# A change to a kernel

A Trainium2 kernel in raw Bass. Each change is traced through the code before it is run; then its result is given, and at the end why.

## The inputs

From the reference program:

~~~python
kernel_name = 'mk_flamingo_gated_d1_seqx_r4_393fa5'
~~~

The reference program's inputs, by name, type and shape:

~~~text
x: float32 [32, 128, 256]
ctx_1024: float32 [32, 128, 256]
mask_1x1xSxS2_bf1: bool [1, 1, 128, 128]
g_xattn: float32 [1]
g_ffn: float32 [1]
L0_xattn_wq: float32 [256, 256]
L0_xattn_wk: float32 [256, 256]
L0_xattn_wv: float32 [256, 256]
L0_xattn_wo: float32 [256, 256]
L0_xattn_wb1: float32 [64, 1]
L0_xattn_wb2: float32 [256, 64]
L0_xattn_wg1: float32 [64, 16]
L0_xattn_wg2: float32 [16, 64]
L0_ffn_router_w: float32 [256, 8]
L0_ffn_w1: float32 [8, 256, 512]
L0_ffn_w2: float32 [8, 512, 256]
~~~

## The kernel

This version passes the check below. Parts that the changes do not touch are left out, as marked.

~~~python
import math
import concourse.bass as bass
from concourse import mybir
from concourse.alu_op_type import AluOpType as ALU
F32 = mybir.dt.float32
BF16 = mybir.dt.bfloat16
U32 = mybir.dt.uint32
U8 = mybir.dt.uint8
ACT = mybir.ActivationFunctionType
AX = mybir.AxisListType
B, S, D = 32, 128, 256
H, DH = 16, 16
P = 128
T = 4
G = B // T
GT = T * S
KC = D // P
# ... lines 18 to 29 left out
NEG = -float(2.0 ** 100)
N_CONTEXT = 512
E, F = 8, 512
FC = F // P
TOK = B * S
REGION = TOK + P
TILES = 72
SPARE = TILES - 2 * TOK // P
TB = 4
RESULTS = TOK + TB * P
PW = D + 4
PAD_ROWS = E * REGION
A_USES = 20
EPS = 1e-5
# ... lines 44 to 51 stand in the diff
    ctx_t = ctxT.rearrange("(c p) t -> p c t", p=P)
    out_t = out.rearrange("b s d -> s b d")
    ctx = ExitStack()
    with ctx:
        def sb(name, shape, dt=F32):
            return ctx.enter_context(nc.sbuf_tensor(name, shape, dt))
        def sem(name):
            return ctx.enter_context(nc.semaphore(name))
        kparts_d = nc.dram_tensor("kparts_d", [D, 3, GT], BF16, kind="Internal").ap()
        qparts_d = nc.dram_tensor("qparts_d", [D, 3, GT], BF16, kind="Internal").ap()
        rows_d = nc.dram_tensor("rows_d", [E * REGION + SPARE * P, PW], F32, kind="Internal").ap()
        ffn_d = nc.dram_tensor("ffn_d", [2 * RESULTS, D], F32, kind="Internal").ap()
        xy = sb("xy", [P, B, D])
# ... lines 65 to 72 left out
        before = sb("before", [P, P], BF16)
# ... lines 74 to 76 left out
        gates = sb("gates", [P, 2])
        graw = sb("graw", [P, 2])
        wq_sb, wk_sb, wv_sb, wo_sb = (sb(n, [P, KC, D]) for n in ("wq_sb", "wk_sb", "wv_sb", "wo_sb"))
# ... lines 80 to 84 left out
        wb2_sb = sb("wb2_sb", [HID, D])
        base = sb("base", [P, KC])
        ctxg = sb("ctxg", [P, KC, GT])
        xn = sb("xn", [P, T, D])
# ... lines 89 to 92 left out
        hid = sb("hid", [P, PAIRS, GT])
        rest = sb("rest", [P, GT])
        krest = sb("krest", [P, GT])
        q3 = sb("q3", [P, KC, 3, GT], BF16)
        k3 = sb("k3", [P, KC, 3, GT], BF16)
        v = sb("v", [P, T, H, VWID])
        pT = sb("pT", [P, NQ, QH * P])
        stats = sb("stats", [P, T, 6])
# ... lines 101 to 106 stand in the diff
        m3T = sb("m3T", [MR * H, P], BF16)
        oS = sb("oS", [P, NQ, P])
        rden = sb("rden", [P, H])
        o = sb("o", [P, D])
        turned = sb("turned", [P, 2 * KC, P])
        stats2 = sb("stats2", [P, 6])
        mv2 = sb("mv2", [P, 2])
        rstd2 = sb("rstd2", [P, 1])
        pay = [sb(f"pay{i}", [P, PW]) for i in range(2)]
        dest = [sb(f"dest{i}", [P, 2], U32) for i in range(2)]
        logit = sb("logit", [P, E])
        top = sb("top", [P, E])
        topi = sb("topi", [P, E], U32)
        topf = sb("topf", [P, 2])
        r1 = sb("r1", [P, 4])
# ... lines 122 to 131 stand in the diff
        thr = sb("thr", [P, E, 32])
        ntile = sb("ntile", [P, E])
        ends = sb("ends", [P, E])
        jump = sb("jump", [P, E])
        iotaj = sb("iotaj", [P, TILES])
        past = sb("past", [P, TILES, E])
        jumps = sb("jumps", [P, TILES, E])
        tile_e = sb("tile_e", [P, TILES])
# ... lines 140 to 146 stand in the diff
        xfT = [xnT[:, i, 0:D].rearrange("p (c t) -> p c t", c=KC) for i in range(2)]
        hT = [qT[:, i, :] for i in range(2)]
        w1t = [hid[:, KC * i:KC * (i + 1), :] for i in range(2)]
        ys = [th[:, i // 2, i % 2 * D:(i % 2 + 1) * D] for i in range(TB)]
        ymeta = [sb(f"ymeta{i}", [P, 6]) for i in range(TB)]
        ydest = [sb(f"ydest{i}", [P, 1], U32) for i in range(TB)]
        fin = [[hid[:, 2 * i + s, :] for s in range(2)] for i in range(2)]
        banks = [ctx.enter_context(nc.psum_tensor(f"bank{i}", [P, 512], F32)) for i in range(8)]
        sq_bank, sk_bank, a_bank, o_bank, u_bank = banks[0:2], banks[2:4], banks[4:6], banks[6], banks[7]
        mT_ps = u_bank[0:MR * H, 0:P // 2].bitcast(BF16)
# ... lines 157 to 161 left out
        const_pool, const_dve = sem("pool_constants"), sem("dve_constants")
        gelu_b, base_mm, base_ok = sem("wb1_gelu"), sem("base_product"), sem("base_ready")
        gates_ok = sem("gates_ready")
        ln_var, ln_rstd, xn_ok = sem("ln_variance"), sem("ln_rstd"), sem("xn_ready")
        a_done, a_free = sem("projection_done"), sem("projection_read")
# ... lines 167 to 170 left out
        s_done, max_done = sem("scores_done"), sem("max_done")
        m3_ok, mT_sb, m_in = sem("max_parts"), sem("max_copied"), sem("max_rows_loaded")
        st_done, exp_done, pv_done = sem("shifted_scores_done"), sem("exp_done"), sem("pv_done")
        os_ok, nat_done, o_ok = sem("strips_copied"), sem("strips_transposed"), sem("o_ready")
        turn_done, turn_sb = sem("turned_done"), sem("turned_ready")
        lo_done, lo_read = sem("output_and_logits_done"), sem("output_and_logits_read")
        m_done = sem("max_turned")
        c_done, c_read = sem("counts_done"), sem("counts_read")
# ... lines 179 to 190 stand in the diff
        f_w1 = sem("w1_of_tile")
        f_y, f_ys = sem("tile_product"), sem("tile_scaled")
        f_out = [sem(f"tile_sent_{i}") for i in range(TB)]
        e_in = [sem("result_parts_even"), sem("result_parts_odd")]
        e_add = sem("result_added")
        e_out = sem("result_stored")
        block = ctx.enter_context(nc.Block())
# ... lines 198 to 200 left out
        def _(sp):
# ... lines 202 to 215 left out
            sp.dma_start(xy[:, T:B, :], x_t[:, T:B, :]).then_inc(c_x, 16)
            def store_k(g, first):
                sp.wait_ge(k3_ok, g + 1)
                sp.sem_inc(sp_passed, 1)
                if not first:
# ... lines 221 to 227 left out
            def store_q(g, c, first):
                sp.wait_ge(q3_ok, KC * g + c + 1)
                sp.sem_inc(sp_passed, 1)
                if not first:
# ... lines 232 to 249 left out
            def group(g, par, last):
                n = T * g
                if not last:
                    sp.wait_ge(a_done, A_USES * (g + 1))
# ... lines 254 to 271 left out
            def load_w2(t):
                sp.wait_ge(st_done, NQ * (T * (G - 1) + t + 1))
                cols = slice(D // T * t, D // T * (t + 1))
# ... lines 275 to 277 left out
            with sp.Fori(0, (G - 2) // 2) as gg:
                group(2 * gg + 1, 1, False)
                group(2 * gg + 2, 0, False)
            group(G - 1, 1, True)
            load_w2(2)
            load_w2(3)
            sp.wait_ge(pad_ok, 1)
            for e in range(E):
                row = sp.value_load(padi[0:1, e:e + 1], min_val=0, max_val=E * REGION - P)
                sp.dma_start(rows_d[bass.ds(row, P), :], zrow[:]).then_inc(pad_in, 16)
            sp.wait_ge(table_ok, 1)
            sp.wait_ge(sc[0], 32 * B // 2)
            sp.wait_ge(sc[1], 32 * B // 2)
            sp.wait_ge(pad_in, 16 * E)
            sp.wait_ge(spare_in, 16 * SPARE)
            def load_tile(j, i, first):
                row = sp.value_load(tile_ru[0:1, bass.ds(j, 1)], min_val=0, max_val=E * REGION + (SPARE - 1) * P)
                if not first:
# ... lines 296 to 304 left out
            def load_result(k, i, first):
                if not first:
                    sp.wait_ge(e_add, k - 1)
                    sp.sem_inc(sp_passed, 1)
                for s in range(2):
                    sp.dma_start(fin[i][s].rearrange("p (u d) -> p u d", d=D),
                                 ffn_d[bass.ds(s * RESULTS + k * 2 * P, 2 * P), :].rearrange("(u p) d -> p u d", p=P))\
                        .then_inc(e_in[i], 16)
            def store_result(k):
                sp.wait_ge(e_add, k + 1)
                sp.sem_inc(sp_passed, 1)
                sp.dma_start(out_t[:, bass.ds(2 * k, 2), :], xy[:, bass.ds(2 * k, 2), :]).then_inc(e_out, 16)
# ... lines 317 to 327 left out
        def _(pool):
            nc.gpsimd.memset(ident[:], 0.0).then_inc(const_pool, 1)
            nc.gpsimd.memset(identb[:], 0.0).then_inc(const_pool, 1)
            nc.gpsimd.memset(before[:], 1.0).then_inc(const_pool, 1)
            pool.wait_ge(const_pool, 3)
            for m in (ident, identb):
                nc.gpsimd.affine_select(out=m[:], in_=m[:], compare_op=ALU.not_equal, fill=1.0, base=0,
                                        pattern=[[-1, P]], channel_multiplier=1).then_inc(const_pool, 1)
# ... lines 336 to 356 stand in the diff
            nc.gpsimd.iota(zrow[:, PW - 1:PW], pattern=[[0, 1]], base=TOK, channel_multiplier=1,
                           allow_small_or_imprecise_dtypes=True).then_inc(const_pool, 1)
            pool.wait_ge(const_pool, CONST_POOL)
            for i in range(SPARE):
                pool.dma_start(rows_d[PAD_ROWS + i * P:PAD_ROWS + (i + 1) * P, :], zrow[:]).then_inc(spare_in, 16)
# ... lines 362 to 367 stand in the diff
                pool.wait_ge(a_free, A_USES * g + KC)
                for c in range(KC):
                    w = (3 * KC - 1) * g + 3 * c
                    nc.gpsimd.tensor_tensor(krest[:], kT[:, c, :], k3[:, c, 0, :], ALU.subtract).then_inc(pch, 1)
                    pool.wait_ge(pch, w + 1)
                    pool.sem_inc(pool_passed, 1)
                    nc.gpsimd.tensor_copy(k3[:, c, 1, :], krest[:]).then_inc(pch, 1)
                    pool.wait_ge(pch, w + 2)
                    last = nc.gpsimd.tensor_tensor(k3[:, c, 2, :], krest[:], k3[:, c, 1, :], ALU.subtract)
                    if c < KC - 1:
# ... lines 378 to 406 stand in the diff
            for t in range(T):
# ... lines 408 to 414 stand in the diff
                pool.indirect_dma_start(ffn_d, bass.IndirectOffsetOnAxis(ap=ydest[i][:, 0:1], axis=0),
                                        ys[i], None).then_inc(f_out[i], 16)
            with pool.Fori(0, TILES // TB) as jj:
                for i in range(TB):
                    send_tile(TB * jj + i, i)
        @block.scalar
        def _(act):
            act.dma_start(xy[:, 0:T, :], x_t[:, 0:T, :]).then_inc(c_x0, 16)
            act.wait_ge(c_small, 16 * SMALL)
            nc.scalar.activation(wb1g[:], wb1_sb[:], ACT.Gelu, scale=math.log(N_CONTEXT)).then_inc(gelu_b, 1)
            nc.scalar.activation(gates[:], graw[:], ACT.Tanh).then_inc(gates_ok, 1)
            def evac(g, u, to, func=None):
                act.wait_ge(a_done, A_USES * g + u + 1)
# ... lines 428 to 430 left out
            def stage_k(g, first):
                if not first:
                    act.wait_ge(k3_ok, g)
                    act.wait_ge(kb, 16 * g)
                for c in range(KC):
                    act.wait_ge(a_done, A_USES * g + c + 1)
# ... lines 437 to 440 left out
            def stage_q(g, first):
                for c in range(KC):
                    evac(g, 2 + c, xnT[:, c, :])
                if not first:
# ... lines 445 to 452 left out
            def stage_v(g, ts=range(T)):
                for t in ts:
                    act.wait_ge(a_done, A_USES * g + 16 + t + 1)
                    nc.scalar.activation(v[:, t, :, 0:DH],
                                         a_bank[t % 2][:, 0:D].rearrange("p (h d) -> p h d", d=DH),
                                         ACT.Copy).then_inc(a_free, 1)
# ... lines 459 to 463 left out
            act.wait_ge(const_pool, CONST_POOL)
            stage_v(0)
            def slot(g, t, a, now, old1, old2):
                n = T * g + t
                if old1:
                    act.wait_ge(pv_done, NQ * n)
                    if old2:
                        act.wait_ge(nat_done, n - 1)
                    nc.scalar.activation(oS[:].rearrange("p c q -> p (c q)"), o_bank[:], ACT.Copy).then_inc(os_ok, 1)
                for c in range(NQ):
                    if now:
                        act.wait_ge(st_done, NQ * n + c + 1)
                        if old1:
                            act.wait_ge(pv_done, NQ * (n - 1) + c + 1)
                        nc.scalar.activation(pT[:, c, :], sk_bank[c % 2][:], ACT.Exp).then_inc(exp_done, 1)
                    if c == 1 and (old1 or old2):
                        a0, a1 = 0 if old1 else KC, 2 * KC if old2 else KC
                        act.wait_ge(turn_done, n)
                        nc.scalar.activation(turned[:, a0:a1, :].rearrange("p c t -> p (c t)"),
                                             u_bank[:, a0 * P:a1 * P], ACT.Copy).then_inc(turn_sb, 1)
                if a and t == 0:
                    stage_k(g + 1, False)
                    stage_q(g + 1, False)
                    hidden(g + 1, 6)
                if a and t == 1:
                    hidden(g + 1, 11)
                if a and t == 2:
                    stage_v(g + 1, (0,))
                if a and t == 3:
                    stage_v(g + 1, (2,))
                if old2:
                    act.wait_ge(gap_ok, n - 1)
                    nc.scalar.activation(r1[:, 1:2], r1[:, 0:1], ACT.Exp).then_inc(gap_exp, 1)
                if a and t == 0:
                    gate(g + 1, 0, 6)
                if a and t == 1:
                    gate(g + 1, 1, 11)
                if a and t == 2:
                    stage_v(g + 1, (1,))
                if a and t == 3:
                    stage_v(g + 1, (3,))
            for t in range(T):
                slot(0, t, True, True, t >= 1, t >= 2)
            with act.Fori(1, G - 1) as g:
                for t in range(T):
                    slot(g, t, True, True, True, True)
            act.wait_ge(st_done, NQ * T * (G - 1))
            for e in range(E):
                act.dma_start(w1_sb[:, e, :, :], w1[e, :, :].rearrange("(c p) f -> p c f", p=P)).then_inc(w1_in, 16)
            for t in range(T):
                slot(G - 1, t, False, True, True, True)
            slot(G, 0, False, False, True, True)
            slot(G, 1, False, False, False, True)
            def tile_x(j, i):
                act.wait_ge(f_xt, j + 1)
                nc.scalar.activation(xfT[i].rearrange("p c t -> p (c t)"), banks[i][:, 0:D], ACT.Copy).then_inc(f_xts, 1)
# ... lines 520 to 536 left out
        def _(dve):
            chain = [0, 0]
            def link(ins):
                chain[0] += 1
                ins.then_inc(dch, 1)
                dve.wait_ge(dch, chain[1] + chain[0])
            def layer_norm_stats(g):
                for t in range(T):
                    link(nc.vector.bn_stats(stats[:, t, :], xy[:, T * g + t, :]))
                for t in range(T):
# ... lines 547 to 560 stand in the diff
                    dve.wait_ge(qb, 16 * (KC * g - (KC - 1 - c)))
                link(nc.vector.scalar_tensor_tensor(qT[:, c, :], th[:, c, :], 1.0, qT[:, c, :], ALU.add, ALU.mult))
                link(nc.vector.tensor_scalar(q3[:, c, 0, :], qT[:, c, :], base[:, c:c + 1], None, ALU.mult))
                link(nc.vector.scalar_tensor_tensor(rest[:], qT[:, c, :], base[:, c:c + 1], q3[:, c, 0, :],
                                                    ALU.mult, ALU.subtract))
                link(nc.vector.tensor_copy(q3[:, c, 1, :], rest[:]))
                ins = nc.vector.tensor_tensor(q3[:, c, 2, :], rest[:], q3[:, c, 1, :], ALU.subtract)
                ins.then_inc(q3_ok, 1)
                if c == 0:
                    dve.wait_ge(q3_ok, KC * g + 1)
            def row_max(n, c):
                dve.wait_ge(s_done, NQ * n + c + 1)
                nc.vector.tensor_reduce(m_neg[:, QH * c:QH * (c + 1)],
                                        sq_bank[c % 2][:].rearrange("p (h k) -> p h k", h=QH),
                                        axis=AX.X, op=ALU.max, negate=True).then_inc(max_done, 1)
            def max_parts(n, first):
                dve.wait_ge(max_done, NQ * (n + 1))
                if not first:
                    dve.wait_ge(m_done, n)
                link(nc.vector.tensor_copy(m3[:, 0, :], m_neg[:]))
                link(nc.vector.tensor_tensor(m_rest[:, 0, :], m_neg[:], m3[:, 0, :], ALU.subtract))
                link(nc.vector.tensor_copy(m3[:, 1, :], m_rest[:, 0, :]))
                nc.vector.tensor_tensor(m3[:, 2, :], m_rest[:, 0, :], m3[:, 1, :], ALU.subtract).then_inc(m3_ok, 1)
            def copy_max(n, first):
                dve.wait_ge(m_done, n + 1)
                if not first:
                    dve.wait_ge(m_in, 16 * n)
                nc.vector.tensor_copy(m3T[:], mT_ps).then_inc(mT_sb, 1)
# ... lines 589 to 595 stand in the diff
            link(nc.vector.tensor_scalar(bias_b[:], mask_u[:], -NEG, NEG, ALU.mult, ALU.add))
            link(nc.vector.tensor_reduce(seen[:, 0:1], mask_u[:, 0, :], axis=AX.X, op=ALU.max))
            link(nc.vector.reciprocal(seen[:, 1:2], seen[:, 0:1]))
            link(nc.vector.tensor_tensor(seen[:, 2:3], seen[:, 0:1], seen[:, 1:2], ALU.mult))
            dve.wait_ge(gates_ok, 1)
            nc.vector.tensor_tensor(seen[:, 3:4], seen[:, 2:3], gates[:, 0:1], ALU.mult).then_inc(const_dve, 1)
            dve.wait_ge(base_mm, 1)
            link(nc.vector.tensor_scalar(base[:], o_bank[:, 0:KC], DH ** -0.5, None, ALU.mult))
            q_parts(0, 0, True)
            q_parts(0, 1, True)
            for c in range(NQ):
                row_max(0, c)
            max_parts(0, True)
            copy_max(0, True)
            row_max(1, 0)
# ... lines 611 to 623 stand in the diff
                            dve.wait_ge(turn_done, n - 1)
                        strips = u_bank[:].rearrange("p (h w) -> p h w", w=VWID)
# ... lines 626 to 635 stand in the diff
                        last = nc.vector.scalar_tensor_tensor(xy[:, n - 1, :], u_bank[:, 0:D], seen[:, 3:4],
                                                              xy[:, n - 1, :], ALU.mult, ALU.add)
                    if old2:
                        last = nc.vector.tensor_copy(logit[:], u_bank[:, D:D + E])
                    last.then_inc(lo_read, 1)
                    dve.wait_ge(lo_read, n)
# ... lines 642 to 678 stand in the diff
                nc.vector.tensor_tensor(r1[:, 0:1], top[:, 1:2], top[:, 0:1], ALU.subtract).then_inc(gap_ok, 1)
                link(nc.vector.max_index(topi[:], top[:], logit[:]))
                link(nc.vector.tensor_copy(topf[:], topi[:, 0:2]))
                for s in range(2):
# ... lines 683 to 721 stand in the diff
            for e in range(1, E):
                link(nc.vector.tensor_tensor(ends[:, e:e + 1], ends[:, e - 1:e], ntile[:, e:e + 1], ALU.add))
            link(nc.vector.tensor_scalar(jump[:], ntile[:], -float(P), float(REGION), ALU.mult, ALU.add))
            link(nc.vector.tensor_tensor(past[:], iotaj[:].unsqueeze(2).to_broadcast([P, TILES, E]),
                                         ends[:].unsqueeze(1).to_broadcast([P, TILES, E]), ALU.is_ge))
            link(nc.vector.tensor_tensor(jumps[:], past[:], jump[:].unsqueeze(1).to_broadcast([P, TILES, E]), ALU.mult))
            link(nc.vector.tensor_reduce(tile_e[:], past[:], axis=AX.X, op=ALU.add))
            link(nc.vector.tensor_scalar(tile_e[:], tile_e[:], float(E - 1), None, ALU.min))
            link(nc.vector.tensor_reduce(tile_r[:], jumps[:], axis=AX.X, op=ALU.add))
            link(nc.vector.scalar_tensor_tensor(tile_r[:], iotaj[:], float(P), tile_r[:], ALU.mult, ALU.add))
# ... lines 732 to 734 left out
            def tile_w1(j, i, first):
                e = dve.value_load(tile_eu[0:1, bass.ds(j, 1)], min_val=0, max_val=E - 1)
                if not first:
# ... lines 738 to 740 left out
            def tile_meta(j, i, jj, first):
                dve.wait_ge(f_in[i], 16 * (jj + 1))
                if not first:
                    dve.wait_ge(f_out[i], 16 * jj)
                m, row = ymeta[i], xf[i]
                w_first, w_second, e_first, tok = (row[:, D + k:D + k + 1] for k in range(4))
                nc.vector.tensor_tensor(m[:, 0:1], tile_e[:, bass.ds(j, 1)], e_first, ALU.is_equal)
                nc.vector.tensor_scalar(m[:, 4:5], tok, float(TOK), float(i * P), ALU.is_ge, ALU.mult)
                link(nc.vector.tensor_tensor(m[:, 1:2], w_first, w_second, ALU.subtract))
                nc.vector.tensor_scalar(m[:, 3:4], m[:, 0:1], -float(RESULTS), float(RESULTS), ALU.mult, ALU.add)
                nc.vector.tensor_tensor(m[:, 5:6], m[:, 4:5], tok, ALU.add)
                link(nc.vector.scalar_tensor_tensor(m[:, 2:3], m[:, 1:2], m[:, 0:1], w_second, ALU.mult, ALU.add))
                link(nc.vector.tensor_tensor(ydest[i][:], m[:, 3:4], m[:, 5:6], ALU.add))
            def tiles(jj, base_, first, last):
                chain[:] = [0, base_]
                for i in range(TB):
# ... lines 757 to 759 left out
                    if not last or i < TB - 1:
                        tile_meta(j + 1, (i + 1) % TB, jj + (i + 1) // TB, first and i < TB - 1)
                    dve.wait_ge(f_y, j + 1)
                    nc.vector.tensor_scalar(ys[i], banks[6 + i % 2][:, 0:D], ymeta[i][:, 2:3], None, ALU.mult).then_inc(f_ys, 1)
# ... lines 764 to 773 left out
            def result(k, i, kk):
                dve.wait_ge(e_in[i], 32 * (kk + 1))
                y2 = xy[:, bass.ds(2 * k, 2), :].rearrange("p u d -> p (u d)")
                nc.vector.tensor_tensor(y2, y2, fin[i][0], ALU.add).then_inc(dch, 1)
                dve.wait_ge(dch, links1 + k + 1)
                nc.vector.tensor_tensor(y2, y2, fin[i][1], ALU.add).then_inc(e_add, 1)
# ... lines 780 to 785 left out
        def _(pe):
            def use(g, u):
                if not isinstance(g, int) or A_USES * g + u >= 2:
                    pe.wait_ge(a_free, A_USES * g + u - 1)
                return a_bank[u % 2]
            def stage_k(g):
                pe.wait_ge(ctx_in, 16 * (g + 1))
                for m in range(KC):
# ... lines 794 to 797 left out
                    last.then_inc(a_done, 1)
            def stage_q(g):
                pe.wait_ge(xn_ok, g + 1)
                for c in range(KC):
                    bank = use(g, 2 + c)
                    for t in range(T):
                        last = nc.tensor.transpose(bank[:, t * P:(t + 1) * P], xn[:, t, c * P:(c + 1) * P], ident[:])
                    last.then_inc(a_done, 1)
                pe.wait_ge(a_free, A_USES * g + 4)
                for m in range(KC):
# ... lines 808 to 811 left out
                    last.then_inc(a_done, 1)
            def hidden(g, c, u, pairs):
                pe.wait_ge(a_free, A_USES * g + 6)
                for p in pairs:
                    bank = use(g, u + p)
                    nc.tensor.matmul(bank[:], g1_sb[:, p, :], qT[:, c, :], start=True, stop=True).then_inc(a_done, 1)
# ... lines 818 to 820 left out
            def gate(g, u):
                bank = use(g, u + PAIRS)
                for p in range(PAIRS):
                    pe.wait_ge(a_free, A_USES * g + u + p + 1)
                    last = nc.tensor.matmul(bank[2 * DH * p:2 * DH * (p + 1), :], g2_sb[:], hid[:, p, :],
                                            start=True, stop=True)
                last.then_inc(a_done, 1)
            def stage_v(g, ts=range(T)):
                for t in ts:
                    bank = use(g, 16 + t)
                    for c in range(KC):
                        last = nc.tensor.matmul(bank[:, 0:D], ctxg[:, c, t * P:(t + 1) * P], wv_sb[:, c, :],
                                                start=c == 0, stop=c == KC - 1)
                    last.then_inc(a_done, 1)
            def bias(bank, side):
                nc.tensor.matmul(bank[:], identb[:], bias_b[:, side, :].unsqueeze(1).to_broadcast([P, QH, P]),
                                 start=True, stop=False)
            def scores(n, g, par, t, c):
                if not isinstance(n, int) or NQ * n + c >= 2:
# ... lines 840 to 851 left out
            def shifted(n, par, t, c):
                if not isinstance(n, int) or NQ * n + c >= 2:
# ... lines 854 to 863 left out
            def values(n, t, c, old1):
                pe.wait_ge(exp_done, NQ * n + c + 1)
                if c == 0 and old1:
# ... lines 867 to 871 left out
            def max_rows(n):
                pe.wait_ge(m3_ok, n + 1)
                pe.sem_inc(pe_passed, 1)
# ... lines 875 to 881 left out
            pe.wait_ge(const_pool, CONST_POOL)
# ... lines 883 to 887 left out
            stage_v(0)
# ... lines 889 to 895 left out
            def bank_read(n, now):
                if now:
                    pe.wait_ge(mT_sb, n + 1)
                if not isinstance(n, int) or n >= 3:
                    pe.wait_ge(c_read, n - 2)
# ... lines 901 to 903 left out
            def slot(g, par, t, a, now, nxt, nxt2, old1, old2):
                n = T * g + t
                for c in range(NQ):
                    if nxt and c < NQ - 2:
                        scores_of(g, par, t, 1, c + 2)
                    if now:
                        shifted(n, par, t, c)
                        if c:
                            values(n, t, c - 1, old1)
                    if c == 0 and old1:
                        pe.wait_ge(os_ok, n)
                        bank_read(n, now)
                        for k in range(NQ):
                            last = nc.tensor.transpose(u_bank[:, k * P:(k + 1) * P], oS[:, k, :], ident[:])
                        last.then_inc(nat_done, 1)
                    if c == 1 and (old1 or old2):
                        if old1:
# ... lines 921 to 923 left out
                        if old2:
                            pe.wait_ge(x2_ok, n - 1)
                        for k in range(2 * KC):
                            of = (o, pay[t % 2])[k // KC]
                            if (old1, old2)[k // KC]:
                                last = nc.tensor.transpose(u_bank[:, k * P:(k + 1) * P], of[:, k % KC * P:(k % KC + 1) * P],
                                                           ident[:])
                        last.then_inc(turn_done, 1)
                if old1 or old2:
                    pe.wait_ge(turn_sb, n)
                    for k in range(KC):
                        if old1:
                            last = nc.tensor.matmul(u_bank[:, 0:D], turned[:, k, :], wo_sb[:, k, :],
                                                    start=k == 0, stop=k == KC - 1)
                    for k in range(KC):
                        if old2:
                            last = nc.tensor.matmul(u_bank[:, D:D + E], turned[:, KC + k, :], wr_sb[:, k, :],
                                                    start=k == 0, stop=k == KC - 1)
                    last.then_inc(lo_done, 1)
                if now:
                    values(n, t, NQ - 1, old1)
                if a and t == 0:
                    stage_k(g + 1)
                if a and t == 1:
# ... lines 948 to 953 stand in the diff
                    pe.wait_ge(lo_read, n)
                else:
                    pe.wait_ge(mT_sb, n + 1)
                if nxt:
                    max_rows(n + 1).then_inc(m_done, 1)
                if a and t == 0:
# ... lines 960 to 967 stand in the diff
                    scores_of(g, par, t, 2, 1)
                if old2:
                    pe.wait_ge(hot_ok, n - 1)
                    if nxt:
                        pe.wait_ge(mT_sb, n + 2)
                    nc.tensor.matmul(u_bank[:, D:D + E], before[:], hotb[:], start=True, stop=True)
                    nc.tensor.matmul(u_bank[:, D + E:D + 2 * E], ones_b[:], hotb[:], start=True, stop=True)\
# ... lines 975 to 979 left out
                if a and t == 2:
                    stage_v(g + 1, (1,))
            for t in range(T):
                slot(0, 0, t, True, True, True, True, t >= 1, t >= 2)
            with pe.Fori(0, (G - 2) // 2) as gg:
                for par in (1, 0):
                    for t in range(T):
                        slot(2 * gg + 2 - par, par, t, True, True, True, True, True, True)
            for t in range(T):
                slot(G - 1, 1, t, False, True, t < T - 1, t < T - 2, True, True)
            slot(G, 0, 0, False, False, False, False, True, True)
            slot(G, 0, 1, False, False, False, False, False, True)
            pe.wait_ge(c_read, B)
            pe.wait_ge(w2_in, 16 * E * T)
            pe.wait_ge(table_ok, 1)
            def tile_x(j, i, k, jj):
                pe.wait_ge(f_in[k], 16 * (jj + 1))
                if not isinstance(j, int) or j >= 2:
# ... lines 998 to 1001 left out
            def tile_h(j, i):
                pe.wait_ge(f_xts, j + 1)
                pe.wait_ge(f_w1, j + 1)
                if not isinstance(j, int) or j >= 2:
# ... lines 1006 to 1011 left out
            def tile_y(j, i):
                e = pe.value_load(tile_eu[0:1, bass.ds(j, 1)], min_val=0, max_val=E - 1)
                pe.wait_ge(f_hs, j + 1)
                if not isinstance(j, int) or j >= 2:
                    pe.wait_ge(f_ys, j - 1)
                for f in range(FC):
                    last = nc.tensor.matmul(banks[6 + i][:, 0:D], hT[i][:, f * P:(f + 1) * P],
# ... lines 1019 to 1038 left out
def kernel(x, ctx_1024, mask_1x1xSxS2_bf1, g_xattn, g_ffn, L0_xattn_wq, L0_xattn_wk, L0_xattn_wv, L0_xattn_wo,
# ... lines 1040 to 1052 left out
    arrays = {
        "x": np.asarray(x),
        "ctxT": np.asarray(ctx_1024).reshape(TOK, D).T,
# ... lines 1056 to 1077 left out
    args.append(nc.dram_tensor("out_0", (B, S, D), F32, kind="ExternalOutput").ap())
# ... lines 1079 to 1081 left out
~~~

## The check

Each version is built for the chip and then run in the instruction-level simulator with its race detector on. The run must end, and the outputs must be finite and agree with the reference within bounds. A version can fail by a data race, a semaphore race, a deadlock, NaN or inf, wrong values, a read of memory that it has not written, or a refusal by the build. The simulator fills memory that was never written with NaN and refuses most reads of bytes that still belong to an earlier tile.

## Change 1, to the kernel above

~~~diff
--- before.py
+++ after.py
@@ -44,8 +44,8 @@
 SMALL = 9
 CONST_POOL = 18
 META_LINKS = 3
-LINKS = 84
-VS, VL, VW, VQ, VQ2 = 0, 1, 1, 1, 0
+ROUTE = 3
+LINKS = 60
 def build(nc, x, ctxT, mask, maskT, gx, gf, wqT, wkT, wvT, woT, wb1, wb2T, gate1, gate2, wr, w1, w2, out):
     from contextlib import ExitStack
     x_t = x.rearrange("b s d -> s b d")
@@ -101,6 +101,7 @@
         mv = sb("mv", [P, T, 2])
         rstd = sb("rstd", [P, T])
         half = sb("half", [P, T])
+        minus1 = sb("minus1", [P, 1])
         m_neg = sb("m_neg", [P, H])
         m_rest = sb("m_rest", [P, 2, H])
         m3 = sb("m3", [P, MR, H], BF16)
@@ -122,10 +123,8 @@
         hot = sb("hot", [P, 3, E])
         hotb = sb("hotb", [P, E], BF16)
         iota8 = sb("iota8", [P, E])
-        region0 = sb("region0", [P, E])
         count = sb("count", [P, E])
         pos = sb("pos", [P, 3, E])
-        destf = sb("destf", [P, 2])
         tokid = sb("tokid", [P, 1])
         rowf = sb("rowf", [P, 1])
         nrow = sb("nrow", [P, E, 32])
@@ -140,7 +139,6 @@
         tile_r = sb("tile_r", [P, TILES])
         tile_eu = sb("tile_eu", [P, TILES], U32)
         tile_ru = sb("tile_ru", [P, TILES], U32)
-        padf = sb("padf", [P, E])
         padi = sb("padi", [P, E], U32)
         zrow = sb("zrow", [P, PW])
         xf = [(q3, k3)[i // 2][:, i % 2, :, :].rearrange("p a t -> p (a t)").bitcast(F32)[:, 0:PW] for i in range(TB)]
@@ -179,12 +177,12 @@
         l2_var, l2_rstd, x2_ok = sem("ln2_variance"), sem("ln2_rstd"), sem("x2_ready")
         gap_ok, gap_exp = sem("gap_ready"), sem("gap_exp")
         hot_ok = sem("hot_ready")
-        dest_ok = sem("dest_ready")
+        dest_ok, rows_ok = sem("weights_ready"), sem("row_numbers_ready")
         sc = [sem("rows_sent_even"), sem("rows_sent_odd")]
         pad_ok, pad_in, spare_in = sem("padding_index"), sem("padding_sent"), sem("spare_tiles_sent")
         table_ok = sem("tile_table")
         sp_passed, pool_passed, dve_passed, pe_passed = (sem(n) for n in ("sp_passed", "pool_passed", "dve_passed", "pe_passed"))
-        dch, ach, pch = sem("dve_chain"), sem("act_chain"), sem("pool_chain")
+        dch, pch, rch = sem("dve_chain"), sem("k_split_chain"), sem("routing_chain")
         f_in = [sem(f"tile_loaded_{i}") for i in range(TB)]
         f_xt, f_xts = sem("tile_transposed"), sem("tile_xT_ready")
         f_h, f_hs = sem("hidden_done"), sem("hidden_silu")
@@ -336,21 +334,21 @@
             nc.gpsimd.affine_select(out=before[:], in_=before[:], compare_op=ALU.is_gt, fill=0.0, base=0,
                                     pattern=[[1, P]], channel_multiplier=-1).then_inc(const_pool, 1)
             nc.gpsimd.memset(half[:], -0.5).then_inc(const_pool, 1)
+            nc.gpsimd.memset(minus1[:], -1.0).then_inc(const_pool, 1)
             nc.gpsimd.memset(v[:], 0.0).then_inc(const_pool, 1)
-            pool.wait_ge(const_pool, 8)
+            pool.wait_ge(const_pool, 9)
             nc.gpsimd.memset(v[:, :, :, DH:DH + 1], 1.0).then_inc(const_pool, 1)
             nc.gpsimd.iota(iota8[:], pattern=[[1, E]], base=0, channel_multiplier=0,
                            allow_small_or_imprecise_dtypes=True).then_inc(const_pool, 1)
-            nc.gpsimd.iota(region0[:], pattern=[[REGION, E]], base=0, channel_multiplier=0,
-                           allow_small_or_imprecise_dtypes=True).then_inc(const_pool, 1)
             nc.gpsimd.iota(tokid[:], pattern=[[0, 1]], base=0, channel_multiplier=1,
                            allow_small_or_imprecise_dtypes=True).then_inc(const_pool, 1)
-            nc.gpsimd.iota(thr[:], pattern=[[0, E], [P, 32]], base=0, channel_multiplier=0,
+            nc.gpsimd.iota(thr[:], pattern=[[REGION, E], [P, 32]], base=0, channel_multiplier=0,
                            allow_small_or_imprecise_dtypes=True).then_inc(const_pool, 1)
             nc.gpsimd.iota(iotaj[:], pattern=[[1, TILES]], base=0, channel_multiplier=0,
                            allow_small_or_imprecise_dtypes=True).then_inc(const_pool, 1)
             nc.gpsimd.memset(zrow[:], 0.0).then_inc(const_pool, 1)
-            nc.gpsimd.memset(count[:], 0.0).then_inc(const_pool, 1)
+            nc.gpsimd.iota(count[:], pattern=[[REGION, E]], base=0, channel_multiplier=0,
+                           allow_small_or_imprecise_dtypes=True).then_inc(const_pool, 1)
             nc.gpsimd.iota(rowf[:], pattern=[[0, 1]], base=0, channel_multiplier=1,
                            allow_small_or_imprecise_dtypes=True).then_inc(const_pool, 1)
             pool.wait_ge(const_pool, CONST_POOL - 1)
@@ -362,6 +360,14 @@
             def rstd_of(g):
                 pool.wait_ge(ln_var, g + 1)
                 nc.gpsimd.tensor_tensor(rstd[:], mv[:, :, 1], half[:], ALU.pow).then_inc(ln_rstd, 1)
+            def layer_norm(g, first):
+                pool.wait_ge(ln_rstd, g + 1)
+                if not first:
+                    pool.wait_ge(a_done, A_USES * (g - 1) + 4)
+                for t in range(T):
+                    ins = nc.gpsimd.tensor_scalar(xn[:, t, :], xy[:, T * g + t, :], mv[:, t, 0:1], rstd[:, t:t + 1],
+                                                  ALU.subtract, ALU.mult)
+                ins.then_inc(xn_ok, 1)
             def split_k(g, first):
                 pool.wait_ge(k3_high, g + 1)
                 pool.sem_inc(pool_passed, 1)
@@ -378,29 +384,51 @@
                         last.then_inc(pch, 1)
                         pool.wait_ge(pch, w + 3)
                 last.then_inc(k3_ok, 1)
-            def rstd2_of(r):
+            def normalise2(r, i, earlier):
                 pool.wait_ge(l2_var, r + 1)
                 nc.gpsimd.tensor_tensor(rstd2[:], mv2[:, 1:2], half[:, 0:1], ALU.pow).then_inc(l2_rstd, 1)
+                pool.wait_ge(l2_rstd, r + 1)
+                if not isinstance(earlier, int) or earlier > 0:
+                    pool.wait_ge(sc[i], 32 * earlier)
+                nc.gpsimd.tensor_scalar(pay[i][:, 0:D], xy[:, r, :], mv2[:, 0:1], rstd2[:, 0:1],
+                                        ALU.subtract, ALU.mult).then_inc(x2_ok, 1)
+            def weights(r, i):
+                pool.wait_ge(gap_exp, r + 1)
+                nc.gpsimd.tensor_scalar(r1[:, 2:3], r1[:, 1:2], 1.0, None, ALU.add).then_inc(rch, 1)
+                pool.wait_ge(rch, ROUTE * r + 1)
+                nc.gpsimd.tensor_tensor(r1[:, 3:4], r1[:, 2:3], minus1[:], ALU.pow).then_inc(rch, 1)
+                pool.wait_ge(rch, ROUTE * r + 2)
+                nc.gpsimd.tensor_tensor(pay[i][:, D:D + 1], r1[:, 3:4], gates[:, 1:2], ALU.mult).then_inc(rch, 1)
+                pool.wait_ge(rch, ROUTE * r + 3)
+                nc.gpsimd.tensor_tensor(pay[i][:, D + 1:D + 2], pay[i][:, D:D + 1], r1[:, 1:2], ALU.mult)
+                nc.gpsimd.tensor_copy(pay[i][:, D + 2:D + 3], topf[:, 0:1])
+                nc.gpsimd.tensor_copy(pay[i][:, D + 3:D + 4], tokid[:])
+                nc.gpsimd.tensor_scalar(tokid[:], tokid[:], float(S), None, ALU.add).then_inc(dest_ok, 1)
             def send(r, i):
                 pool.wait_ge(dest_ok, r + 1)
+                pool.sem_inc(pool_passed, 1)
+                pool.wait_ge(rows_ok, r + 1)
                 pool.sem_inc(pool_passed, 1)
                 for s in range(2):
                     pool.indirect_dma_start(rows_d, bass.IndirectOffsetOnAxis(ap=dest[i][:, s:s + 1], axis=0),
                                             pay[i][:], None).then_inc(sc[i], 16)
             rstd_of(0)
+            layer_norm(0, True)
             split_k(0, True)
-            def slot(g, t, a, old1, old3):
+            def slot(g, t, a, old1, old2):
                 n = T * g + t
                 if a and t == 0:
                     rstd_of(g + 1)
-                if old3:
-                    send(n - 3, (t + 1) % 2)
+                    layer_norm(g + 1, False)
                 if old1:
-                    rstd2_of(n - 1)
+                    normalise2(n - 1, (t + 1) % 2, 2 * g + (t - 1) // 2)
+                if old2:
+                    weights(n - 2, t % 2)
+                    send(n - 2, t % 2)
                 if a and t == 0:
                     split_k(g + 1, False)
             for t in range(T):
-                slot(0, t, True, t >= 1, t >= 3)
+                slot(0, t, True, t >= 1, t >= 2)
             with pool.Fori(1, G - 1) as g:
                 for t in range(T):
                     slot(g, t, True, True, True)
@@ -408,7 +436,6 @@
                 slot(G - 1, t, False, True, True)
             slot(G, 0, False, True, True)
             slot(G, 1, False, False, True)
-            slot(G, 2, False, False, True)
             def send_tile(j, i):
                 pool.wait_ge(f_ys, j + 1)
                 pool.sem_inc(pool_passed, 1)
@@ -547,14 +574,6 @@
                     dve.sem_inc(dve_passed, 1)
                     link(nc.vector.bn_aggr(mv[:, t, :], stats[:, t, :]))
                 nc.vector.tensor_scalar(mv[:, :, 1], mv[:, :, 1], EPS, None, ALU.add).then_inc(ln_var, 1)
-            def layer_norm(g, first):
-                dve.wait_ge(ln_rstd, g + 1)
-                if not first:
-                    dve.wait_ge(a_done, A_USES * (g - 1) + 4)
-                for t in range(T):
-                    ins = nc.vector.tensor_scalar(xn[:, t, :], xy[:, T * g + t, :], mv[:, t, 0:1], rstd[:, t:t + 1],
-                                                  ALU.subtract, ALU.mult)
-                ins.then_inc(xn_ok, 1)
             def q_parts(g, c, first):
                 dve.wait_ge(a_free, A_USES * g + (11 if c == 0 else 16))
                 if not first:
@@ -589,7 +608,6 @@
             nc.vector.memset(stack[KR:KR + MR, 0, 1, :, :].bitcast(F32), TWO_ONES).then_inc(const_dve, 1)
             dve.wait_ge(c_x0, 16)
             layer_norm_stats(0)
-            layer_norm(0, True)
             nc.vector.memset(ones_b[:], 1.0).then_inc(const_dve, 1)
             nc.vector.memset(stack[KR:KR + MR, 1, 1, :, :].bitcast(F32), TWO_ONES).then_inc(const_dve, 1)
             dve.wait_ge(c_small, 16 * SMALL)
@@ -611,13 +629,11 @@
             dve.wait_ge(mT_sb, 1)
             dve.wait_ge(const_pool, CONST_POOL)
             dve.wait_ge(const_dve, 4)
-            def slot(g, t, a, nxt, nxt2, old1, old2, old3, reused):
+            def slot(g, t, a, nxt, nxt2, old1, old2):
                 n = T * g + t
                 for c in range(NQ):
                     if nxt and c < NQ - 1:
                         row_max(n + 1, c + 1)
-                    if c == 0 and old2:
-                        normalise2(n - 2, t % 2, 2 * g + t // 2 - 1, reused)
                     if c == 0 and old1:
                         dve.wait_ge(nat_done, n)
                         if old2:
@@ -626,10 +642,14 @@
                         link(nc.vector.reciprocal(rden[:], strips[:, :, DH]))
                         nc.vector.tensor_tensor(o[:].rearrange("p (h d) -> p h d", d=DH), strips[:, :, 0:DH],
                                                 rden[:].unsqueeze(2).to_broadcast([P, H, DH]), ALU.mult).then_inc(o_ok, 1)
-                    extra(c, g, t, a, n, old3)
+                    if c == 0 and a and t == 0:
+                        layer_norm_stats(g + 1)
+                    if c == 1 and a and t == 1:
+                        q_parts(g + 1, 0, False)
+                    if c == 0 and a and t == 2:
+                        q_parts(g + 1, 1, False)
                 if nxt:
                     max_parts(n + 1, False)
-                extra(4, g, t, a, n, old3)
                 if old1 or old2:
                     dve.wait_ge(lo_done, n)
                     if old1:
@@ -642,37 +662,24 @@
                 if nxt:
                     copy_max(n + 1, False)
                 if old2:
+                    if not isinstance(n, int) or n >= 3:
+                        dve.wait_ge(dest_ok, n - 2)
                     experts_of(n - 2)
-                extra(5, g, t, a, n, old3)
                 if nxt2:
                     row_max(n + 2, 0)
-                extra(6, g, t, a, n, old3)
                 if old2:
                     dve.wait_ge(c_done, n - 1)
-                    link(nc.vector.tensor_tensor(pos[:, 0, :], u_bank[:, D:D + E], count[:], ALU.add))
+                    nc.vector.tensor_tensor(pos[:, 0, :], u_bank[:, D:D + E], count[:], ALU.add)
                     nc.vector.tensor_tensor(count[:], u_bank[:, D + E:D + 2 * E], count[:], ALU.add).then_inc(c_read, 1)
+                    dve.wait_ge(c_read, n - 1)
+                    link(nc.vector.tensor_tensor(pos[:, 1:3, :], pos[:, 0:1, :].to_broadcast([P, 2, E]), hot[:, 0:2, :],
+                                                 ALU.mult))
+                    nc.vector.tensor_reduce(dest[t % 2][:], pos[:, 1:3, :], axis=AX.X, op=ALU.add).then_inc(rows_ok, 1)
                 if old1:
                     link(nc.vector.bn_stats(stats2[:], xy[:, n - 1, :]))
                     dve.sem_inc(dve_passed, 1)
                     link(nc.vector.bn_aggr(mv2[:], stats2[:]))
                     nc.vector.tensor_scalar(mv2[:, 1:2], mv2[:, 1:2], EPS, None, ALU.add).then_inc(l2_var, 1)
-            def extra(w, g, t, a, n, old3):
-                if w == VS and a and t == 0:
-                    layer_norm_stats(g + 1)
-                if w == VL and a and t == 0:
-                    layer_norm(g + 1, False)
-                if w == VW and old3:
-                    weights_and_rows(n - 3, (t + 1) % 2)
-                if w == VQ and a and t == 1:
-                    q_parts(g + 1, 0, False)
-                if w == VQ2 and a and t == 2:
-                    q_parts(g + 1, 1, False)
-            def normalise2(r, i, kth, reused):
-                dve.wait_ge(l2_rstd, r + 1)
-                if reused:
-                    dve.wait_ge(sc[i], 32 * kth)
-                nc.vector.tensor_scalar(pay[i][:, 0:D], xy[:, r, :], mv2[:, 0:1], rstd2[:, 0:1],
-                                        ALU.subtract, ALU.mult).then_inc(x2_ok, 1)
             def experts_of(r):
                 dve.sem_inc(dve_passed, 1)
                 link(nc.vector.max(top[:], logit[:]))
@@ -683,39 +690,20 @@
                     ins = nc.vector.tensor_scalar(hot[:, s, :], iota8[:], topf[:, s:s + 1], None, ALU.is_equal)
                 link(ins)
                 nc.vector.tensor_tensor(hotb[:], hot[:, 0, :], hot[:, 1, :], ALU.add).then_inc(hot_ok, 1)
-            def weights_and_rows(r, i):
-                dve.wait_ge(c_read, r + 1)
-                link(nc.vector.tensor_tensor(pos[:, 0, :], pos[:, 0, :], region0[:], ALU.add))
-                for s in range(2):
-                    ins = nc.vector.tensor_tensor(pos[:, 1 + s, :], pos[:, 0, :], hot[:, s, :], ALU.mult)
-                link(ins)
-                link(nc.vector.tensor_reduce(destf[:], pos[:, 1:3, :], axis=AX.X, op=ALU.add))
-                nc.vector.tensor_copy(dest[i][:], destf[:])
-                dve.wait_ge(gap_exp, r + 1)
-                link(nc.vector.tensor_scalar(r1[:, 2:3], r1[:, 1:2], 1.0, None, ALU.add))
-                link(nc.vector.reciprocal(r1[:, 3:4], r1[:, 2:3]))
-                link(nc.vector.tensor_scalar(pay[i][:, D:D + 1], r1[:, 3:4], gates[:, 1:2], None, ALU.mult))
-                nc.vector.tensor_tensor(pay[i][:, D + 1:D + 2], pay[i][:, D:D + 1], r1[:, 1:2], ALU.mult)
-                nc.vector.tensor_copy(pay[i][:, D + 2:D + 3], topf[:, 0:1])
-                nc.vector.tensor_copy(pay[i][:, D + 3:D + 4], tokid[:])
-                nc.vector.tensor_scalar(tokid[:], tokid[:], float(S), None, ALU.add).then_inc(dest_ok, 1)
-                dve.wait_ge(dest_ok, r + 1)
             for t in range(T):
-                slot(0, t, True, True, True, t >= 1, t >= 2, t >= 3, False)
+                slot(0, t, True, True, True, t >= 1, t >= 2)
             first_links = chain[0]
             with dve.Fori(1, G - 1) as g:
                 chain[:] = [0, first_links + (g - 1) * LINKS]
                 for t in range(T):
-                    slot(g, t, True, True, True, True, True, True, True)
+                    slot(g, t, True, True, True, True, True)
                 assert chain[0] == LINKS, chain[0]
             chain[:] = [0, first_links + (G - 2) * LINKS]
             for t in range(T):
-                slot(G - 1, t, False, t < T - 1, t < T - 2, True, True, True, True)
-            slot(G, 0, False, False, False, True, True, True, True)
-            slot(G, 1, False, False, False, False, True, True, True)
-            slot(G, 2, False, False, False, False, False, True, True)
-            link(nc.vector.tensor_tensor(padf[:], count[:], region0[:], ALU.add))
-            nc.vector.tensor_copy(padi[:], padf[:]).then_inc(pad_ok, 1)
+                slot(G - 1, t, False, t < T - 1, t < T - 2, True, True)
+            slot(G, 0, False, False, False, True, True)
+            slot(G, 1, False, False, False, False, True)
+            nc.vector.tensor_copy(padi[:], count[:]).then_inc(pad_ok, 1)
             link(nc.vector.tensor_tensor(nrow[:], count[:].unsqueeze(2).to_broadcast([P, E, 32]), thr[:], ALU.is_gt))
             link(nc.vector.tensor_reduce(ntile[:], nrow[:], axis=AX.X, op=ALU.add))
             link(nc.vector.tensor_copy(ends[:, 0:1], ntile[:, 0:1]))
@@ -948,6 +936,8 @@
                     hidden(g + 1, 1, 11, range(PAIRS // 2))
                 if a and t == 3:
                     stage_v(g + 1, (2,))
+                if a and t == 2:
+                    stage_v(g + 1, (0,))
                 if nxt2:
                     scores_of(g, par, t, 2, 0)
                 if old1 or old2:
@@ -960,8 +950,6 @@
                     stage_q(g + 1)
                 if a and t == 1:
                     hidden(g + 1, 1, 11, range(PAIRS // 2, PAIRS))
-                if a and t == 2:
-                    stage_v(g + 1, (0,))
                 if a and t == 3:
                     stage_v(g + 1, (3,))
                 if nxt2:
~~~

### Trace

1. The diff in order.
- Constants: `ROUTE = 3`, `LINKS` 84 to 60, the V* placements removed.
- Buffers: `minus1` [P,1] added; `region0`, `destf`, `padf` removed.
- Semaphores: `rows_ok` and `rch` added, `ach` dropped, `dest_ok` renamed in meaning.
- Pool constants: `minus1` memset, a wait of 9, `thr` and `count` now carrying REGION*e.
- Pool: takes `layer_norm`, `normalise2` and `weights`; `send` now serves row n-2 and also waits on `rows_ok`; slot(G,2) removed.
- DVE: loses those jobs; `experts_of` gets a `dest_ok` wait; `pos`, `count` and `dest` are reworked; `padi` is copied from `count`.
- PE: `stage_v(g + 1, (0,))` moves earlier in slot t=2.

2. Constant count. Three memsets, two selects on the identities, one on `before`, then `half`, `minus1` and `v` make 9, which matches `pool.wait_ge(const_pool, 9)`. The v ones make 10, iota8 11, tokid 12, thr 13, iotaj 14, zrow 15, count 16, rowf 17 and the zrow iota 18. `CONST_POOL = 18` and the wait for 17 both fit. Closed.

3. LINKS. Per slot, `weights_and_rows` held six links: pos, the product, destf, r1, reciprocal and pay. They go. The pos add loses one and the new product gains one. That is 6 fewer per slot, 24 per group, and 84-24=60. Closed by the arithmetic.

4. Values. `count` starts at REGION*e, so pos is already an absolute row. `is_gt` against thr = REGION*e+128k gives the same tile count, and `padi` equals the former sum. The largest value is below 8*4224=33792, exact in fp32. `dest` is now a U32 output of `tensor_reduce`; the previous form went through F32. The Trainium skill does not say that such an output is refused, so a small doubt about the build remains.

5. pos and count. The pos add reads `count`, and the next DVE instruction writes it. Could that write pass the read? The Trainium skill's TensorE page states that DVE is strict FIFO. This is a write after a read. The read-after-write of pos is covered by `dve.wait_ge(c_read, n - 1)`: row n-2's increment brings c_read to n-1, and the pos add stands before it in the queue.

6. `layer_norm` on Pool. `mv` comes from DVE before ln_var, Pool's pow waits for that, and `pool.wait_ge(ln_rstd, g + 1)` precedes the use. Does DVE overwrite mv early? Stats(g+1) at slot(g,0) come after q_parts(g,·), which waited on a_free. That depends on PE's stage_q(g), which waited `xn_ok` g+1. Overwriting xn waits for a_done 20(g-1)+4, when both transpose units are finished. Closed.

7. `normalise2`. Row r=n-1, `earlier = 2 * g + (t - 1) // 2`. At n=3: r=2, i=0, earlier=1, and row 0 was sent in slot 2. At g=3, t=0: r=11, i=1, earlier=5, rows 1,3,5,7,9, the last sent in slot 11. At n=32: r=31, earlier=15, rows 1 to 29. Every send issued on that parity is counted, so no partial DMA count meets the wait. PE's read of the old pay is behind that send through weights and gap_exp. DVE's next mv2 write follows lo_done n, and PE had waited `x2_ok, n - 1`. Closed.

8. `dest[t % 2]` on DVE. Row n-2 overwrites the indices of row n-4. normalise2(n-2) waited for that send through sc[i], then x2_ok, PE's products and lo_done lead to DVE. Closed by the PE line `pe.wait_ge(x2_ok, n - 1)`.

9. Cycles. DVE slot n waits `dest_ok, n - 2`, row n-3, which Pool does in slot n-1 after ACT's gap_exp of slot n-1. Pool's split_k follows send(n-2) in slot(g,0), so it does not hold that back. send(n-2) needs rows_ok n-1, after c_done n-1, from PE's counts; those need hot_ok, not split_k(g+1). stage_q(g+1) needs xn_ok, which Pool reaches before any wait of slot n's tail. No cycle in the printed lines. The moved stage_v(0) waits for a_free 20(g+1)+15, units 0 to 14, which ACT reads by slot t=1. Between its two places at t=2 there are only scores, the lo_read wait and max_rows. Its unit order is kept.

10. `weights`. rch: three increments per row, waits ROUTE*r+1, +2, +3; row 0 gives 1,2,3 and row 31 gives 94,95,96. Pool itself rewrites r1 columns 2 and 3. ACT's next write of r1[:,1:2] follows gap_ok, which DVE posts after the dest_ok wait. `gates` was written by ACT before gap_exp.

11. The moved read of `topf`: `nc.gpsimd.tensor_copy(pay[i][:, D + 2:D + 3], topf[:, 0:1])`. Who writes it? In experts_of, DVE runs the r1 subtraction with `.then_inc(gap_ok, 1)`, then `link(nc.vector.max_index(...))`, then `link(nc.vector.tensor_copy(topf[:], topi[:, 0:2]))`. So gap_ok fires before topf is written, and through gap_ok `pool.wait_ge(gap_exp, r + 1)` inherits only what preceded gap_ok. Does another Pool wait cover it? In slots with old1, normalise2(n-1) stands first and waits l2_var n. DVE posts that at the end of its slot n, after experts_of(n-2). For n=2 to 32 this closes.

12. The last slot. Pool calls `slot(G, 1, False, False, True)`: n=33, old1 False, old2 True. normalise2 is not called. weights(31,1) runs after only gap_exp 32. The latest earlier Pool waits are in slot(G,0): l2_var 32, l2_rstd 32, sc[1] 480, gap_exp 31, rch 91 to 93, dest_ok 31 and rows_ok 31, none needing more than DVE's slot 32. DVE writes topf for row 31 in its slot 33, after gap_ok 32. The three rch waits are Pool's own increments. `rows_ok` 32 would cover the write, but `send` waits for it only after `weights` has read topf. So for row 31 nothing orders the DVE write of topf with the Pool read. Before, DVE did both in order.

13. The reverse direction, DVE overwriting topf while Pool reads row n-3, is closed by `dve.wait_ge(dest_ok, n - 2)`. Each Q7 core runs in order, so dest_ok on the final tokid op covers the copies before it.

14. Weighing. The counts, the send parities and the slot hand-offs hold. The fault is the unordered pair on `topf` at row 31, present on every schedule because no semaphore path exists. Timing may leave the value right, since ACT's exponential and four Pool ops lie between, but a race detector needs no wrong value. The lesser doubt is the U32 reduce output at build. Forecast: a data race on `topf` between DVE and Pool in the last routing slot.

Verdict before the run: it fails with a data race (chance of passing: 8 in 100).

### Result

The version was refused by the build.

~~~text
ValueError: Not accumulating in float32! This might be a precision bug. Fix or silence `with nc.allow_low_precision(reason=...):`
  line 1067, in kernel: build(nc, *args)
  line 563, in build: @block.vector
  line 694, in _: slot(0, t, True, True, True, t >= 1, t >= 2)
  line 677, in slot: nc.vector.tensor_reduce(dest[t % 2][:], pos[:, 1:3, :], axis=AX.X, op=ALU.add).then_inc(rows_ok, 1)
~~~

## Trying a fix

The build stops in the first DVE slot with `old2` true: `tensor_reduce(dest[t % 2][:], ...)` adds, and `dest` is U32, so the sum is not accumulated in float32. Step 4 held this only as a doubt. The change set it off by dropping `destf` and the converting copy. The repair has to give the reduce an F32 output and convert afterwards; silencing the message would not. The reduce gains a link, one per slot and four per group, so `LINKS` becomes 64. The other new U32 output, `padi`, is a plain copy. Behind this lies the race of steps 11 and 12: for row 31 `weights` reads `topf` after `gap_exp` alone. A wait for `rows_ok` there covers the write, which precedes that increment on DVE.

~~~diff
--- before.py
+++ after.py
@@ -46,5 +46,5 @@
 META_LINKS = 3
 ROUTE = 3
-LINKS = 60
+LINKS = 64
 def build(nc, x, ctxT, mask, maskT, gx, gf, wqT, wkT, wvT, woT, wb1, wb2T, gate1, gate2, wr, w1, w2, out):
     from contextlib import ExitStack
@@ -126,4 +126,5 @@
         count = sb("count", [P, E])
         pos = sb("pos", [P, 3, E])
+        destf = sb("destf", [P, 2])
         tokid = sb("tokid", [P, 1])
         rowf = sb("rowf", [P, 1])
@@ -395,4 +396,5 @@
             def weights(r, i):
                 pool.wait_ge(gap_exp, r + 1)
+                pool.wait_ge(rows_ok, r + 1)
                 nc.gpsimd.tensor_scalar(r1[:, 2:3], r1[:, 1:2], 1.0, None, ALU.add).then_inc(rch, 1)
                 pool.wait_ge(rch, ROUTE * r + 1)
@@ -675,5 +677,6 @@
                     link(nc.vector.tensor_tensor(pos[:, 1:3, :], pos[:, 0:1, :].to_broadcast([P, 2, E]), hot[:, 0:2, :],
                                                  ALU.mult))
-                    nc.vector.tensor_reduce(dest[t % 2][:], pos[:, 1:3, :], axis=AX.X, op=ALU.add).then_inc(rows_ok, 1)
+                    link(nc.vector.tensor_reduce(destf[:], pos[:, 1:3, :], axis=AX.X, op=ALU.add))
+                    nc.vector.tensor_copy(dest[t % 2][:], destf[:]).then_inc(rows_ok, 1)
                 if old1:
                     link(nc.vector.bn_stats(stats2[:], xy[:, n - 1, :]))
~~~

The sum is F32 again and the copy makes the row numbers, as before the change. The link count is 60 + 4 = 64, which the assertion checks. For rows 0 to 30 the new Pool wait is already met, since DVE posts `rows_ok` before the `l2_var` that `normalise2` awaits; for row 31 `send` needed it anyway, so no cycle arises. The remaining risk is another hazard in the work moved to Pool that the refusal hid. Chance of passing: 77 in 100.

The patched version passed the check.

The run confirms that the float32 sum with its copy builds, that 64 links fit and that no race is reported; the patched version was not run on a chip. For the check it cures the fault. `padi` is not a "new U32 output": the kernel already wrote it by `tensor_copy`. The try also said that the repair "has to" give the reduce an F32 output. The message itself offers a second way through the build, `nc.allow_low_precision`, and step 4 shows that these sums are exact in fp32; no run tried that way. No run tested the new wait alone. For row 31 it also holds back the `r1` arithmetic; directly before the `topf` copy it would not.

## Why change 1 failed

The builder's rule, known here only from its message and from the patched version that builds, appears to go by the dtype of an add-reduction's output and not by the values. The rows stay below 33792, so it objects to the form, and no wrong number is shown. Before the change the sum went into `destf`, an F32 tile, and `nc.vector.tensor_copy(dest[i][:], destf[:])` converted it afterwards. That split protected these lines.

On a chip. The build refuses this version, so no program exists and nothing reaches a chip.

The trace in hindsight. Step 4 went wrong in its weighing. It noted "`dest` is now a U32 output of `tensor_reduce`; the previous form went through F32", proved the values exact, and kept only "a small doubt about the build". Exactness was taken as nearly settling it, although the removed pair of reduce and copy showed how the passing code kept that reduction in float32. Step 14 repeated the error by ranking the doubt below a race, although a build refusal comes before any run.

The race of steps 11 and 12 follows from the printed waits, but no run showed it: the refusal came first, and the patched version already orders that read.

To carry over. When a change folds a float32 reduction and its integer copy into one instruction, check the dtype of the add-reduction's output against the builder's float32 rule before arguing from exact values, and rank a build refusal ahead of any race.
